# Residual stack: gated FFN, time mixing, mixture of experts, flow attention

A Trainium2 kernel in raw Bass, and a series of changes to it. Each change is traced through the code, then its result is given.

The activations stay in the SBUF buffer `X`, and four stages (`ffn0`, `mixing`, `experts`, `flow`) work through them in chunks of `CH` = 512 tokens, each four tiles of 128. One call of `step` serves up to three chunks: `lead` prepares chunk i + 1, `mid` computes chunk i and `lag` merges chunk i - 1 back into `X`. The tensor engine multiplies and transposes into eight PSUM banks, the scalar engine normalises and applies activations, the vector engine combines and adds to `X`, and GPSIMD forms the low halves of split operands. In `experts` the inner loop over `u` runs through `NU` hidden blocks, and the lead and lag work is hung on chosen values of `u`. Order between engines comes from counting semaphores, whose targets in `experts` are mostly computed from the chunk index and `u`.

## The inputs

The reference program's inputs, by name, type and shape:

~~~text
L0_attn_x: float32 [4, 1024, 128]
L0_attn_time_decay: float32 [1, 1, 128]
L0_attn_time_first: float32 [1, 1, 128]
L0_attn_time_mix_k: float32 [1, 1, 128]
L0_attn_time_mix_v: float32 [1, 1, 128]
L0_attn_time_mix_r: float32 [1, 1, 128]
L0_attn_Wk: float32 [128, 128]
L0_attn_Wv: float32 [128, 128]
L0_attn_Wr: float32 [128, 128]
L0_attn_Wo: float32 [128, 128]
L0_ffn_w_gate: int32 [384, 128]
L0_ffn_w_up: int32 [384, 128]
L0_ffn_w_down: int32 [128, 384]
L1_attn_Wq: float32 [128, 128]
L1_attn_bq: float32 [128]
L1_attn_Wk: float32 [128, 128]
L1_attn_bk: float32 [128]
L1_attn_Wv: float32 [128, 128]
L1_attn_bv: float32 [128]
L1_attn_Wo: float32 [128, 128]
L1_attn_bo: float32 [128]
L1_ffn_ln_gamma: float32 [128]
L1_ffn_ln_beta: float32 [128]
L1_ffn_abel_w: float32 [128, 128]
L1_ffn_abel_b: float32 [128]
L1_ffn_moe_gate_w: float32 [128, 8]
L1_ffn_moe_gate_b: float32 [8]
L1_ffn_ew1: float32 [8, 128, 256]
L1_ffn_eb1: float32 [8, 256]
L1_ffn_ew2: float32 [8, 256, 128]
L1_ffn_eb2: float32 [8, 128]
L1_ffn_gens: float32 [3, 128, 128]
L1_ffn_gc_w: float32 [256, 1]
L1_ffn_gc_b: float32 [1]
~~~

## The kernel

This version passes the check below. Parts that the changes do not touch are left out, as marked.

~~~python
from contextlib import ExitStack
import concourse.bass as bass
from concourse import mybir
ALU = mybir.AluOpType
ACT = mybir.ActivationFunctionType
F32 = mybir.dt.float32
F16 = mybir.dt.float16
I32 = mybir.dt.int32
U32 = mybir.dt.uint32
AX = mybir.AxisListType
RMAX = bass.bass_isa.ReduceOp.max
P = 128
TILES = 4
CH = P * TILES
LN_EPS = 1e-5
FLOW_EPS = 1e-6
QSCALE = 1.0 / 127.0
WS = 64.0
TAYLOR = 10
SQUARINGS = 16
HEADS = 16
HD = P // HEADS
SKEW = 5
MM1_BANK = (0, 1, 2, 0, 1, 2, 0, 1, 2, 0, 1, 2, 0, 1, 2, 1)
FAR = -1e38
def bank_free(u):
# ... lines 27 to 29 left out
    return 1 + max(v for v, b in enumerate(MM1_BANK) if b == MM1_BANK[u]) - len(MM1_BANK)
def after(eng, sem, count):
    if isinstance(count, int) and count <= 0:
        return
    eng.wait_ge(sem, count)
# ... lines 35 to 42 left out
    def at(self, chunk):
        self.base, self.n = self.per_chunk * chunk, 0
    def link(self, instruction, wait=None):
        instruction.then_inc(self.sem, 1)
        self.n += 1
        if wait:
            wait(self.eng, self.sem, self.base + self.n)
        else:
            self.eng.wait_ge(self.sem, self.base + self.n)
# ... lines 52 to 79 left out
def macaron_kernel(nc, ins, out):
    B, T, C = ins["L0_attn_x"].shape
    TOK = B * T
    NCH = TOK // CH
    NT = TOK // P
    HB = ins["L0_ffn_w_gate"].shape[0] // P
    E, _, EH = ins["L1_ffn_ew1"].shape
    EB = EH // P
    NU = E * EB
    NROT = ins["L1_ffn_gens"].shape[0]
    assert C == P and T == 2 * CH and NCH % 2 == 0 and NU % 8 == 0 and HB == 3
    ctx = ExitStack()
    with ctx:
        ctx.enter_context(nc.allow_non_contiguous_dma(reason="small vectors and permuted rows of weights"))
        def sb(name, shape, dt=F32):
            return ctx.enter_context(nc.sbuf_tensor(name, shape, dt))
        def sem(name):
            return ctx.enter_context(nc.semaphore(name))
        bank = [ctx.enter_context(nc.psum_tensor(f"bank{i}", [P, CH], F32)) for i in range(8)]
        X = sb("X", [P, NT * P])
# ... lines 100 to 319 left out
        LN = Semaphores()
# ... lines 321 to 325 left out
        FF = Semaphores()
# ... lines 327 to 339 left out
        TM = Semaphores()
# ... lines 341 to 360 left out
        MO = Semaphores()
# ... lines 362 to 390 left out
        FL = Semaphores()
# ... lines 392 to 411 left out
        N_CONST = 10
        N_MOE = 13
        N_FLOW = 4 + 2 + 1 + 2 * (2 * HD - 1)
        CREDIT = 1
# ... lines 416 to 434 left out
        stored = ctx.enter_context(nc.semaphore("stored"))
# ... lines 436 to 494 left out
        def _(pool):
# ... lines 496 to 528 left out
                def link(instruction):
                    norm_chain.link(instruction)
# ... lines 531 to 546 left out
            def ffn0(S, first, number):
                norm(number)
                def step(i, p, lead, mid, lag):
                    if mid:
                        for j in range(HB):
                            u = HB * p + j
                            pool.wait_ge(S.hhi, HB * i + j + 1)
                            pool.tensor_tensor(f0.hlo[:, u, :], f0.h[:, u % 2, :], f0.hhi[:, u, :],
                                               ALU.subtract).then_inc(S.hlo, 1)
                pipeline(pool, first, NCH, step)
            def mixing(S, first, number):
                norm(number)
                pool.wait_ge(S.init, 1)
                def step(i, p, lead, mid, lag):
                    o = p * CH
                    if mid:
                        pool.wait_ge(S.arg_q, i + 1)
                        pool.tensor_tensor(tm.arg[:, 2, :], tm.PM[:, o:o + CH], tm.q, ALU.subtract)\
                            .then_inc(S.arg3, 1)
                    if lead:
                        n = (1 - p) * CH
                        pool.wait_ge(S.xn, i + 2)
                        pool.tensor_tensor(tm.D, tm.XN[:, 1 + n:1 + n + CH], tm.XN[:, n:n + CH],
                                           ALU.subtract).then_inc(S.d, 1)
                    if mid:
                        pool.wait_ge(S.ex, 4 * i + 4)
                        pool.wait_ge(S.scans, 2 * i + 2)
                        pool.tensor_tensor(tm.n1, tm.ex[:, 2, :], tm.SA[:, o:o + CH], ALU.mult)\
                            .then_inc(S.n12, 1)
                        pool.tensor_tensor(tm.n2, tm.ex[:, 2, :], tm.SB[:, o:o + CH], ALU.mult)\
                            .then_inc(S.n12, 1)
                pipeline(pool, first, NCH, step)
            def experts(S, first, number):
                norm(number, twice=True)
                def step(i, p, lead, mid, lag):
                    def low(u):
                        pool.wait_ge(S.hhi, NU * i + u + 1)
                        pool.tensor_tensor(mo.hlo[:, u % 8, :], mo.hw[:, u % 4, :], mo.hhi[:, u % 8, :],
                                           ALU.subtract).then_inc(S.hlo, 1)
                    for u in range(NU):
                        if mid:
                            low(u)
                pipeline(pool, first, NCH, step)
            def flow(S, first, number):
# ... lines 591 to 594 left out
                def step(i, p, lead, mid, lag):
                    if mid:
                        pool.wait_ge(S.sig, 2 * i + 2)
                        pool.tensor_tensor(fl.NK, fl.k, fl.NRM[:, p, :], ALU.mult).then_inc(S.nqk, 1)
                        pool.tensor_tensor(fl.NQ, fl.q, fl.NRM[:, p, :], ALU.mult).then_inc(S.nqk, 1)
                    for o in range(HD):
                        if lag:
                            pool.wait_ge(S.s, HD * (i - 1) + o + 1)
                            after(pool, S.out, HD * (i - 1) + max(o - 3, 0) + CREDIT)
                            pool.tensor_tensor(fl.pd[:, o % 4, :], fl.S[:, o, :], fl.qq[:, 1 - p, :],
                                               ALU.mult).then_inc(S.pd, 1)
# ... lines 606 to 609 left out
        def _(act):
            A = act.activation
            def setup():
# ... lines 613 to 622 left out
                act.wait_ge(S0.w_moe, 16 * N_MOE)
                A(ew1hi[:, :, :], sm.ew1, ACT.Copy, scale=WS).then_inc(S0.e1hi, 1)
                A(abhi[:, :], sm.ab, ACT.Copy, scale=WS).then_inc(S0.e1hi, 1)
                act.wait_ge(S0.rtp, 1)
                A(sm.rotT.rearrange("p a b -> p (a b)"), bank[7][:, 0:NROT * P], ACT.Copy).then_inc(S0.pair, 1)
# ... lines 628 to 630 left out
                A(sm.R, bank[7][:, 0:P], ACT.Copy).then_inc(S0.r, 1)
                act.wait_ge(S0.small, 1)
                for n in range(2):
                    A(sm.eb2T[:, n, :], bank[4][:, 0:E], ACT.Copy).then_inc(S0.eb2T, 1)
                for g in range(NU // TILES):
                    act.wait_ge(S0.ft, g + 1)
                    A(sm.blkT.rearrange("p a b -> p (a b)"), bank[0][:, :], ACT.Copy).then_inc(S0.fT, 1)
                    act.wait_ge(S0.fm, g + 1)
                    A(ew2hi[:, TILES * g:TILES * g + TILES, :].rearrange("p a b -> p (a b)"), bank[1][:, :],
                      ACT.Copy, scale=WS).then_inc(S0.fhi, 1)
                act.wait_ge(S0.fm, NU // TILES + 1)
                A(ebhi[:, :], bank[2][0:2 * E, 0:P], ACT.Copy, scale=WS).then_inc(S0.fhi, 1)
            def normalise(z, zp, c, sem, first, number, scale, bias):
                if isinstance(c, int) and c < first + 2:
                    act.wait_ge(LN.rstd, 2 * number - (c == first))
                for t in range(TILES):
                    tile = (c - first) * TILES + t
                    last = A(z[:, zp, t * P:(t + 1) * P], X[:, bass.ds((c - first) * CH + t * P, P)], ACT.Identity,
                             bias=bias[:, bass.ds(tile, 1)], scale=scale[:, bass.ds(tile, 1)])
                last.then_inc(sem, 1)
            def ffn0(S, first, number):
                def step(i, p, lead, mid, lag):
                    def low(j):
                        act.wait_ge(S.h, HB * i + j + 1)
                        A(f0.hhi[:, HB * p + j, :], f0.h[:, (HB * p + j) % 2, :], ACT.Copy).then_inc(S.hhi, 1)
                    for j in range(HB):
                        if mid:
                            act.wait_ge(S.gu, HB * i + j + 1)
                            A(f0.sg[:, (HB * p + j) % 2, :], bank[1 + (HB * p + j) % 2][:, :], ACT.Silu,
                              scale=QSCALE).then_inc(S.sg, 1)
                        if lead and j == 0:
                            normalise(f0.z, 1 - p, i + 1, S.z, first, number, rstd, nbias)
                        if mid and j:
                            low(j - 1)
                        if lag and j == 1:
                            act.wait_ge(S.down_mm, i)
                            A(f0.y, bank[5][:, :], ACT.Copy).then_inc(S.y, 1)
                    if lead:
                        act.wait_ge(S.tr, i + 2)
                        A(f0.xhi[:, 1 - p, :], bank[0][:, :], ACT.Copy).then_inc(S.xhi, 1)
                    if mid:
                        low(HB - 1)
                pipeline(act, first, NCH, step)
            def mixing(S, first, number):
                def step(i, p, lead, mid, lag):
                    if mid:
                        o = p * CH
                        act.wait_ge(S.args, 3 * i + 1)
                        A(tm.ex[:, 0, :], tm.arg[:, 0, :], ACT.Exp).then_inc(S.ex, 1)
                        act.wait_ge(S.args, 3 * i + 2)
                        A(tm.ex[:, 1, :], tm.arg[:, 1, :], ACT.Exp).then_inc(S.ex, 1)
                        act.wait_ge(S.args, 3 * i + 3)
                        A(tm.ex[:, 3, :], tm.arg[:, 3, :], ACT.Exp).then_inc(S.ex, 1)
                        act.wait_ge(S.arg3, i + 1)
                        A(tm.ex[:, 2, :], tm.arg[:, 2, :], ACT.Exp).then_inc(S.ex, 1)
                    if lead:
                        normalise(tm.z, 1 - p, i + 1, S.z, first, number, rstd, nbias)
                        act.wait_ge(S.tr, i + 2)
                        n = 1 + (1 - p) * CH
                        A(tm.XN[:, n:n + CH], bank[0][:, :], ACT.Copy).then_inc(S.xn, 1)
                    if mid:
                        act.wait_ge(S.kv, 3 * i + 3)
                        A(tm.sr, bank[3 + 3 * p][:, :], ACT.Sigmoid).then_inc(S.sr, 1)
                        act.wait_ge(S.den, i + 1)
                        A(tm.lnd, tm.den, ACT.Ln).then_inc(S.dex, 1)
                        act.wait_ge(S.dex, 2 * i + 1)
                        A(tm.r0, tm.lnd, ACT.Exp, scale=-1.0).then_inc(S.dex, 1)
                pipeline(act, first, NCH, step)
            def experts(S, first, number):
                def step(i, p, lead, mid, lag):
                    def high(c, u):
                        act.wait_ge(S.hw, NU * c + u + 1)
                        after(act, S.mm2, NU * c + u - 7)
                        A(mo.hhi[:, u % 8, :], mo.hw[:, u % 4, :], ACT.Copy).then_inc(S.hhi, 1)
                    for u in range(NU):
                        if mid:
                            act.wait_ge(S.mm1, NU * i + u + 1)
                            after(act, S.hw, NU * i + u - 3)
                            A(mo.hf[:, u % 4, :], bank[MM1_BANK[u]][:, :], ACT.Gelu, scale=1.0 / WS,
                              bias=eb1[:, u:u + 1]).then_inc(S.gelu, 1)
                            if u:
                                high(i, u - 1)
                        if lead and u == 1:
                            normalise(mo.z2, 1 - p, i + 1, S.z, first, number, rr, nbias2)
                        if lead and u == 5:
                            act.wait_ge(S.tr, i + 2)
                            A(mo.xn, bank[6][:, :], ACT.Identity, scale=gamma[:, :], bias=beta[:, :])\
                                .then_inc(S.xn, 1)
                        if lag and u == 8:
                            act.wait_ge(S.gate, i)
                            A(mo.tg, bank[6][:, :], ACT.Tanh, scale=0.5, bias=gcbh[:, :]).then_inc(S.tg, 1)
                        if lead and u == 11:
                            act.wait_ge(S.dtop, i + 2)
                            A(mo.th, mo.dtop, ACT.Tanh, scale=0.5).then_inc(S.th, 1)
                        if lead and u == NU - 1:
                            act.wait_ge(S.abel_mm, i + 2)
                            A(mo.ab[:, 1 - p, :], bank[7][:, :], ACT.Gelu, scale=1.0 / WS, bias=abel_b[:, :])\
                                .then_inc(S.abel, 1)
                    if mid:
                        high(i, NU - 1)
                pipeline(act, first, NCH, step)
            def flow(S, first, number):
                def step(i, p, lead, mid, lag):
                    if mid:
                        for n, dst in enumerate((fl.q, fl.k)):
                            act.wait_ge(S.qk, 2 * i + n + 1)
                            after(act, S.kcqq, 2 * i)
                            A(dst, bank[1 + n][:, :], ACT.Sigmoid, bias=fb[:, n:n + 1]).then_inc(S.sig, 1)
                        for n in range(2):
                            act.wait_ge(S.den, 4 * i + n + 1)
                            A(fl.lnd[:, n, :], bank[3 + n][:, :], ACT.Ln).then_inc(S.lnr, 1)
                        for n in range(2):
                            act.wait_ge(S.lnr, 4 * i + n + 1)
                            A(fl.r[:, n, :], fl.lnd[:, n, :], ACT.Exp, scale=-1.0).then_inc(S.lnr, 1)
                    if lead:
                        normalise(fl.z, 1 - p, i + 1, S.z, first, number, rstd, nbias)
                        act.wait_ge(S.tr, i + 2)
                        after(act, S.v, HD * i)
                        A(fl.xn[:, 1 - p, :], bank[0][:, :], ACT.Copy).then_inc(S.xn, 1)
                    if mid:
                        act.wait_ge(S.c12, 2 * i + 1)
                        A(fl.sa, fl.c[:, 0, :], ACT.Sigmoid, scale=-1.0).then_inc(S.sa_cs, 1)
                        act.wait_ge(S.c12, 2 * i + 2)
                        A(fl.cs, fl.c[:, 1, :], ACT.Exp, scale=-1.0).then_inc(S.sa_cs, 1)
                pipeline(act, first, NCH, step)
            setup()
            stages(act, ffn0, mixing, experts, flow)
        @block.vector
        def _(dve):
            TS, TT, STT = dve.tensor_scalar, dve.tensor_tensor, dve.scalar_tensor_tensor
            flat = "p a b -> p (a b)"
            def setup():
# ... lines 763 to 772 left out
                for k in range(3):
                    dve.wait_ge(S0.f0hi, k + 1)
                    TT(f0lo[:, k, :], bank[k][:, 0:HB * P], f0hi[:, k, :], ALU.subtract).then_inc(S0.f0lo, 1)
                dve.wait_ge(S0.norm, 1)
                for r in range(NROT):
# ... lines 778 to 823 left out
                for g in range(NU // TILES):
                    dve.wait_ge(S0.fhi, g + 1)
                    STT(out=ew2lo[:, TILES * g:TILES * g + TILES, :].rearrange(flat), in0=bank[1][:, :], scalar=WS,
                        in1=ew2hi[:, TILES * g:TILES * g + TILES, :].rearrange(flat), op0=ALU.mult,
                        op1=ALU.subtract).then_inc(S0.flo, 1)
                dve.wait_ge(S0.fhi, NU // TILES + 1)
                STT(out=eblo[:, :], in0=bank[2][0:2 * E, 0:P], scalar=WS, in1=ebhi[:, :], op0=ALU.mult,
                    op1=ALU.subtract).then_inc(S0.flo, 1)
            def tile_stats(c):
                for t in range(TILES):
# ... lines 834 to 836 left out
            def variances(number):
                dve.wait_ge(LN.bn, NCH * number)
                col = lambda k: stats[:, :, k:k + 1].rearrange("p t o -> p (t o)")
                link = norm_chain.link
                TT(veps[:, :], col(1), col(4), ALU.subtract).then_inc(LN.dve, 1)
                TT(var[:, :], col(2), col(5), ALU.add).then_inc(LN.dve, 1)
                norm_chain.n += 2
# ... lines 844 to 849 left out
            def add_to_x(c, first, in0, scalar, sem):
                xc = X[:, bass.ds((c - first) * CH, CH)]
                STT(out=xc, in0=in0, scalar=scalar, in1=xc, op0=ALU.mult, op1=ALU.add).then_inc(sem, 1)
            def finish_x(c, first, in0, scalar, sem, count):
                add_to_x(c, first, in0, scalar, sem)
                wait_apart(dve, sem, count)
                tile_stats(c - first)
            def ffn0(S, first, number):
# ... lines 858 to 860 left out
                def step(i, p, lead, mid, lag):
                    if mid:
                        for j in range(HB):
                            u = (HB * p + j) % 2
                            dve.wait_ge(S.sg, HB * i + j + 1)
                            after(dve, S.hlo, HB * i + j - 1)
                            STT(out=f0.h[:, u, :], in0=bank[3 + u][:, :], scalar=QSCALE, in1=f0.sg[:, u, :],
                                op0=ALU.mult, op1=ALU.mult).then_inc(S.h, 1)
                    if lead:
                        dve.wait_ge(S.xhi, i + 2)
                        TT(f0.xlo[:, 1 - p, :], bank[0][:, :], f0.xhi[:, 1 - p, :], ALU.subtract)\
                            .then_inc(S.xlo, 1)
                    if lag:
                        dve.wait_ge(S.down, i)
                        finish_x(i - 1, first, bank[7][:, :], 0.5 * QSCALE, S.x, i + CREDIT)
                pipeline(dve, first, NCH, step)
            def mixing(S, first, number):
# ... lines 878 to 886 left out
                def step(i, p, lead, mid, lag):
                    o = p * CH
                    if mid:
                        own.at(i)
                    if mid:
                        k, v = bank[2 + 3 * p - 1][:, :], bank[2 + 3 * p][:, :]
                        before, now = slice(o, o + CH), slice(o + 1, o + 1 + CH)
                        dve.wait_ge(S.kv, 3 * i + 1)
                        own.link(dve.tensor_tensor_scan(tm.PM[:, now], w.to_broadcast([P, CH]), k,
                                                        tm.PM[:, o:o + 1] if p else FAR, ALU.add, ALU.max))
                        STT(out=tm.q, in0=k, scalar=u, in1=tm.PM[:, before], op0=ALU.add, op1=ALU.max)\
                            .then_inc(S.arg_q, 1)
                        STT(out=tm.arg[:, 0, :], in0=tm.PM[:, before], scalar=w, in1=tm.PM[:, now], op0=ALU.add,
                            op1=ALU.subtract).then_inc(S.args, 1)
                        TT(tm.arg[:, 1, :], k, tm.PM[:, now], ALU.subtract).then_inc(S.args, 1)
                        dve.wait_ge(S.arg_q, i + 1)
                        STT(out=tm.arg[:, 3, :], in0=k, scalar=u, in1=tm.q, op0=ALU.add, op1=ALU.subtract)\
                            .then_inc(S.args, 1)
                    if lag:
                        dve.wait_ge(S.out, i)
                        finish_x(i - 1, first, bank[7][:, :], -1.0, S.x, i + CREDIT)
                    if mid:
                        dve.wait_ge(S.kv, 3 * i + 2)
                        dve.wait_ge(S.ex, 4 * i + 2)
                        own.link(TT(tm.f2v, tm.ex[:, 1, :], v, ALU.mult))
                        dve.tensor_tensor_scan(tm.SB[:, now], tm.ex[:, 0, :], tm.ex[:, 1, :],
                                               tm.SB[:, o:o + 1] if p else 0.0, ALU.mult, ALU.add)\
                           .then_inc(S.scans, 1)
                        dve.tensor_tensor_scan(tm.SA[:, now], tm.ex[:, 0, :], tm.f2v,
                                               tm.SA[:, o:o + 1] if p else 0.0, ALU.mult, ALU.add)\
                           .then_inc(S.scans, 1)
                        dve.wait_ge(S.ex, 4 * i + 3)
                        own.link(TT(tm.e2v, tm.ex[:, 3, :], v, ALU.mult))
                    if lead:
                        n = (1 - p) * CH
                        dve.wait_ge(S.d, i + 2)
                        for m, dst in enumerate((tm.xk, tm.xv, tm.xr)):
                            after(dve, S.kv, 3 * i + m + 1)
                            STT(out=dst, in0=tm.D, scalar=mix(m), in1=tm.XN[:, n:n + CH], op0=ALU.mult,
                                op1=ALU.add).then_inc(S.xkvr, 1)
                    if mid:
                        dve.wait_ge(S.n12, 2 * i + 2)
                        TT(tm.den, tm.n2, tm.ex[:, 3, :], ALU.add).then_inc(S.den, 1)
                        own.link(TT(tm.num, tm.n1, tm.e2v, ALU.add))
                        dve.wait_ge(S.dex, 2 * i + 2)
                        dve.wait_ge(S.den, i + 1)
                        own.link(TT(tm.t, tm.den, tm.r0, ALU.mult))
                        own.link(STT(out=tm.t, in0=tm.t, scalar=2.0, in1=tm.r0, op0=ALU.subtract, op1=ALU.mult))
                        own.link(TT(tm.num, tm.num, tm.t, ALU.mult))
                        dve.wait_ge(S.sr, i + 1)
                        own.close()
                        TT(tm.y[:, p, :], tm.num, tm.sr, ALU.mult).then_inc(S.y, 1)
                pipeline(dve, first, NCH, step)
            def experts(S, first, number):
                variances(number)
                own = Chain(dve, S.own, 12)
                def step(i, p, lead, mid, lag):
                    n = 1 - p
                    for u in range(NU):
                        if mid:
                            dve.wait_ge(S.gelu, NU * i + u + 1)
                            dve.wait_ge(S.wb, E * i + u // EB + 1)
                            after(dve, S.hlo, NU * i + u - 3)
                            TT(mo.hw[:, u % 4, :], mo.hf[:, u % 4, :], bank[3 + (u // EB) % 2][:, :], ALU.mult)\
                                .then_inc(S.hw, 1)
                        if lag and u == 5:
                            dve.wait_ge(S.mm2, NU * i)
                            STT(out=mo.dm, in0=bank[5][:, :], scalar=1.0 / WS, in1=mo.ab[:, n, :],
                                op0=ALU.mult, op1=ALU.subtract).then_inc(S.dm, 1)
                        if lead and u == 6:
                            dve.wait_ge(S.xn, i + 2)
                            dve.tensor_copy(mo.xhi[:, n, :], mo.xn).then_inc(S.xhi, 1)
                            dve.wait_ge(S.xhi, i + 2)
                            TT(mo.xlo[:, n, :], mo.xn, mo.xhi[:, n, :], ALU.subtract).then_inc(S.xlo, 1)
                        if lead and u == 7:
                            dve.wait_ge(S.z, i + 2)
                            if isinstance(i, int) and i < first + 1:
                                dve.wait_ge(LN.rstd, 2 * number - (i + 1 == first))
                            for t in range(TILES):
                                tile = X[:, bass.ds((i + 1 - first) * CH + t * P, P)]
                                c = bass.ds((i + 1 - first) * TILES + t, 1)
                                last = TS(tile, tile, keep[:, c], shift[:, c], ALU.mult, ALU.add)
                            last.then_inc(S.zadd, 1)
                        if lag and u == 9:
                            dve.wait_ge(S.tg, i)
                            own_t = STT(out=mo.m, in0=mo.tg, scalar=1.0, in1=mo.dm, op0=ALU.add, op1=ALU.mult)
                            own_t.then_inc(S.m, 1)
                            dve.wait_ge(S.m, i)
                            STT(out=mo.r, in0=mo.m, scalar=0.5, in1=mo.ab[:, n, :], op0=ALU.mult, op1=ALU.add)\
                                .then_inc(S.r, 1)
                        if lead and u == 10:
                            own.at(i + 1)
                            dve.wait_ge(S.logits, i + 2)
                            own.link(TT(mo.lgs, bank[7][:, 0:TILES * E].rearrange("p (t e) -> p t e", e=E),
                                        gate_b4[:, :, :], ALU.add), wait_apart)
                            for t in range(TILES):
                                last = dve.max(mo.top[:, t, :], mo.lgs[:, t, :])
                            own.link(last)
                            TT(mo.dtop.rearrange("p (t o) -> p t o", o=1), mo.top[:, :, 0:1], mo.top[:, :, 1:2],
                               ALU.subtract).then_inc(S.dtop, 1)
                            for t in range(TILES):
                                last = dve.max_index(mo.topi[:, t, :], mo.top[:, t, :], mo.lgs[:, t, :])
                            own.link(last)
                            own.link(dve.tensor_copy(mo.topf, mo.topi))
                            for m in range(2):
                                own.link(TT(mo.eq[:, m, :, :], iota8[:, :, :],
                                            mo.topf[:, :, m:m + 1].to_broadcast([P, TILES, E]), ALU.is_equal))
                        if lead and u == 12:
                            dve.wait_ge(S.th, i + 2)
                            own.link(TS(mo.w12[:, 0, :], mo.th, 0.5, 0.5, ALU.mult, ALU.add))
                            own.link(TS(mo.w12[:, 1, :], mo.th, -0.5, 0.5, ALU.mult, ALU.add))
                            for m in range(2):
                                wm = mo.w12[:, m, :].rearrange("p (t o) -> p t o", o=1)
                                own.link(TT(mo.eq[:, m, :, :], mo.eq[:, m, :, :],
                                            wm.to_broadcast([P, TILES, E]), ALU.mult))
                            own.link(TT(mo.wd, mo.eq[:, 0, :, :], mo.eq[:, 1, :, :], ALU.add))
                            own.link(dve.tensor_copy(mo.wp[:, :, 0:E], mo.wd))
                            own.close()
                            TT(mo.wp[:, :, E:2 * E], mo.wd, mo.wp[:, :, 0:E], ALU.subtract).then_inc(S.wpair, 1)
                        if lag and u == 13:
                            dve.wait_ge(S.rT, i)
                            dve.wait_ge(S.zadd, i)
                            if first == 0:
                                finish_x(i - 1, first, bank[6][:, :], 0.5, S.x, i)
                            else:
                                add_to_x(i - 1, first, bank[6][:, :], 0.5, S.x)
                        if lead and u == 14:
                            dve.wait_ge(S.wpT, i + 2)
                            dve.tensor_copy(mo.wT[:, n, :], bank[7][0:2 * E, 0:CH // 2].bitcast(F16))\
                               .then_inc(S.wT, 1)
                pipeline(dve, first, NCH, step)
            def flow(S, first, number):
                variances(number)
                own = Chain(dve, S.own, 13)
                dve.wait_ge(S0.nrm, 1)
                dve.reciprocal(fl.INV, fl.NRM).then_inc(S.inv, 1)
                dve.wait_ge(S.inv, 1)
                for n, sem in enumerate((S.x, S.kv, S.out)):
                    dve.memset(spare[:, 1 + n:2 + n], 0.0).then_inc(sem, CREDIT)
# ... lines 1026 to 1029 left out
                def step(i, p, lead, mid, lag):
                    n = 1 - p
                    def turn(o):
# ... lines 1033 to 1035 left out
                        dve.wait_ge(S.v, g + 1)
                        STT(out=fl.kv[:, o % 2, :], in0=bank[5 + o % 2][:, :], scalar=bvR[:, o:o + 1],
                            in1=fl.kc[:, n, :], op0=ALU.add, op1=ALU.mult).then_inc(S.kv, 1)
                        dve.wait_ge(S.kv, g + 1 + CREDIT)
# ... lines 1040 to 1044 left out
                    if mid:
# ... lines 1046 to 1048 left out
                        own.link(running(fl.Cq, fl.q, p, FLOW_EPS))
                        STT(out=fl.pr[:, 0, :], in0=fl.q, scalar=FLOW_EPS, in1=fl.Ck, op0=ALU.add,
                            op1=ALU.mult).then_inc(S.pr, 1)
                        STT(out=fl.pr[:, 1, :], in0=fl.k, scalar=FLOW_EPS, in1=fl.Cq, op0=ALU.add,
                            op1=ALU.mult).then_inc(S.pr, 1)
                    if mid:
                        for m in range(2):
                            dve.wait_ge(S.lnr, 4 * i + 3 + m)
                            own.link(TT(fl.t, bank[3 + m][:, :], fl.r[:, m, :], ALU.mult))
                            own.link(STT(out=fl.rd[:, m, :], in0=fl.t, scalar=2.0, in1=fl.r[:, m, :],
                                         op0=ALU.subtract, op1=ALU.mult))
                        dve.wait_ge(S.nqk, 2 * i + 2)
# ... lines 1061 to 1099 left out
        def _(pe):
            mm, tr = pe.matmul, pe.transpose
            def three(dst, whi, wlo, xhi, xlo, start=True, stop=True):
                mm(dst, whi, xhi, start=start, stop=False, skip_group_check=True)
                mm(dst, whi, xlo, start=False, stop=False, skip_group_check=True)
                return mm(dst, wlo, xhi, start=False, stop=stop, skip_group_check=True)
            def setup():
# ... lines 1107 to 1159 left out
                mm(bank[2][0:2 * E, 0:P], sm.eb2T.rearrange("p a b -> p (a b)"), sm.R, start=True, stop=True)\
                    .then_inc(S0.fm, 1)
            def turn_chunk(z, zp, sem_z, value, sem_out, to=0):
                pe.wait_ge(sem_z, value)
                for t in range(TILES):
                    last = tr(bank[to][:, t * P:(t + 1) * P], z[:, zp, t * P:(t + 1) * P], ident[:, :])
                last.then_inc(sem_out, 1)
            def ffn0(S, first, number):
                def step(i, p, lead, mid, lag):
                    for j in range(HB):
                        if mid:
                            if j == 0:
                                pe.wait_ge(S.xlo, i + 1)
                            b = (HB * p + j) % 2
                            after(pe, S.h, HB * i + j - 1)
                            cols = slice(j * P, (j + 1) * P)
                            for k, dst in ((0, bank[1 + b]), (1, bank[3 + b])):
                                last = three(dst[:, :], f0hi[:, k, cols], f0lo[:, k, cols], f0.xhi[:, p, :],
                                             f0.xlo[:, p, :])
                            last.then_inc(S.gu, 1)
                        if lag and j == 0:
                            pe.wait_ge(S.hlo, HB * i)
                            for m in range(HB):
                                u = HB * (1 - p) + m
                                w = slice(m * P, (m + 1) * P)
                                last = three(bank[5][:, :], f0hi[:, 2, w], f0lo[:, 2, w], f0.hhi[:, u, :],
                                             f0.hlo[:, u, :], start=(m == 0), stop=(m == HB - 1))
                            last.then_inc(S.down_mm, 1)
                    if lead:
                        turn_chunk(f0.z, 1 - p, S.z, i + 2, S.tr)
                    if lag:
                        pe.wait_ge(S.y, i)
                        after(pe, S.x, i - 1 + CREDIT)
                        for t in range(TILES):
                            tok = slice(t * P, (t + 1) * P)
                            last = tr(bank[7][:, tok], f0.y[:, tok], ident[:, :])
                        last.then_inc(S.down, 1)
                pipeline(pe, first, NCH, step)
            def mixing(S, first, number):
                def step(i, p, lead, mid, lag):
                    if mid:
                        for m, x in enumerate((tm.xk, tm.xv, tm.xr)):
                            pe.wait_ge(S.xkvr, 3 * i + m + 1)
                            mm(bank[1 + 3 * p + m][:, :], waT[:, m, :], x, start=True, stop=True)\
                                .then_inc(S.kv, 1)
                    if lag:
                        pe.wait_ge(S.y, i)
                        after(pe, S.x, i - 1 + CREDIT)
                        for t in range(TILES):
                            tok = slice(t * P, (t + 1) * P)
                            last = mm(bank[7][:, tok], tm.y[:, 1 - p, tok], waT[:, 3, :], start=True, stop=True)
                        last.then_inc(S.out, 1)
                    if lead:
                        turn_chunk(tm.z, 1 - p, S.z, i + 2, S.tr)
                pipeline(pe, first, NCH, step)
            def experts(S, first, number):
                def step(i, p, lead, mid, lag):
                    n = 1 - p
                    def second(c, cp, u):
                        pe.wait_ge(S.hlo, NU * c + u + 1)
                        if u == 0:
                            after(pe, S.dm, c)
                            mm(bank[5][:, :], ebhi[:, :], mo.wT[:, cp, :], start=True, stop=False,
                               skip_group_check=True)
                            mm(bank[5][:, :], eblo[:, :], mo.wT[:, cp, :], start=False, stop=False,
                               skip_group_check=True)
                        three(bank[5][:, :], ew2hi[:, u, :], ew2lo[:, u, :], mo.hhi[:, u % 8, :],
                              mo.hlo[:, u % 8, :], start=False, stop=(u == NU - 1)).then_inc(S.mm2, 1)
                    for u in range(NU):
                        if mid:
                            if u == 0:
                                pe.wait_ge(S.xlo, i + 1)
                            if u % EB == 0:
                                e = u // EB
                                if e == 0:
                                    pe.wait_ge(S.wT, i + 1)
                                after(pe, S.hw, NU * i + EB * (e - 1))
                                mm(bank[3 + e % 2][:, :], sel[:, e, :], mo.wT[:, p, :], start=True, stop=True)\
                                    .then_inc(S.wb, 1)
                            after(pe, S.gelu, NU * i + bank_free(u))
                            three(bank[MM1_BANK[u]][:, :], ew1hi[:, u, :], ew1lo[:, u, :], mo.xhi[:, p, :],
                                  mo.xlo[:, p, :]).then_inc(S.mm1, 1)
                        if lag and u < SKEW - 1:
                            for v in range(NU - SKEW + u, NU - SKEW + u + (2 if u == SKEW - 2 else 1)):
                                second(i - 1, n, v)
                        if mid and u >= SKEW:
                            second(i, p, u - SKEW)
                        if lead and u == 4:
                            turn_chunk(mo.z2, n, S.z, i + 2, S.tr, 6)
                        if lag and u == 7:
                            pe.wait_ge(S.dm, i)
                            if lead:
                                pe.wait_ge(S.xn, i + 2)
                            mm(bank[6][:, :], gc12w[:, :], mo.ab[:, n, :], start=True, stop=False)
                            mm(bank[6][:, :], gc2w[:, :], mo.dm, start=False, stop=True).then_inc(S.gate, 1)
                        if lead and u == 8:
                            pe.wait_ge(S.xn, i + 2)
                            after(pe, S.abel, i + 1)
                            for t in range(TILES):
                                last = mm(bank[7][:, t * E:(t + 1) * E], mo.xn[:, t * P:(t + 1) * P], gate_w[:, :],
                                          start=True, stop=True)
                            last.then_inc(S.logits, 1)
                        if lag and u == 11:
                            pe.wait_ge(S.r, i)
                            for t in range(TILES):
                                tok = slice(t * P, (t + 1) * P)
                                last = tr(bank[6][:, tok], mo.r[:, tok], ident[:, :])
                            last.then_inc(S.rT, 1)
                        if lead and u == 13:
                            pe.wait_ge(S.wpair, i + 2)
                            turned = bank[7][0:2 * E, 0:CH // 2].bitcast(F16)
                            for t in range(TILES):
                                last = tr(turned[:, t * P:(t + 1) * P], mo.wp[:, t, :], ident16[:, :])
                            last.then_inc(S.wpT, 1)
                        if lead and u == NU - 1:
                            pe.wait_ge(S.wT, i + 2)
                            pe.wait_ge(S.xlo, i + 2)
                            three(bank[7][:, :], abhi[:, :], ablo[:, :], mo.xhi[:, n, :], mo.xlo[:, n, :])\
                                .then_inc(S.abel_mm, 1)
                pipeline(pe, first, NCH, step)
            def flow(S, first, number):
                def step(i, p, lead, mid, lag):
                    def turned_v(o):
                        after(pe, S.kv, HD * (i - 1) + max(o - 1, 0) + CREDIT)
                        mm(bank[5 + o % 2][:, :], WvR[:, o, :], fl.xn[:, 1 - p, :], start=True, stop=True)\
                            .then_inc(S.v, 1)
                    def project(o):
                        pe.wait_ge(S.pd, HD * (i - 1) + o + 1)
                        if o == 0:
                            after(pe, S.x, i - 1 + CREDIT)
                        for t in range(TILES):
                            tok = slice(t * P, (t + 1) * P)
                            if o == 0:
                                mm(bank[7][:, tok], ones[:, :], bo[:, :], start=(t == 0), stop=False,
                                   skip_group_check=True)
                            last = mm(bank[7][:, tok], fl.pd[:, o % 4, tok], WoR[:, o, :], start=False,
                                      stop=(o == HD - 1), skip_group_check=True)
                        last.then_inc(S.out, 1)
                    def sums(first, count):
                        for m in range(2):
                            pe.wait_ge(S.pr, count + m)
                            mm(bank[3 + m][:, :], blockones[:, :], fl.pr[:, m, :], start=True, stop=True)\
                                .then_inc(S.den, 1)
                    if lag:
                        turned_v(0)
                        turned_v(1)
                    if mid:
                        pe.wait_ge(S.xn, i + 1)
                        after(pe, S.sig, 2 * i)
                        for m in range(2):
                            mm(bank[1 + m][:, :], fw[:, m, :], fl.xn[:, p, :], start=True, stop=True)\
                                .then_inc(S.qk, 1)
                        sums(0, 4 * i + 1)
                    if lag:
                        for o in (2, 3):
                            turned_v(o)
                        project(0)
                    if lead:
                        turn_chunk(fl.z, 1 - p, S.z, i + 2, S.tr)
                    if mid:
                        sums(1, 4 * i + 3)
                    if lag:
                        for o in range(4, HD):
                            turned_v(o)
                            project(o - 3)
                        for o in range(HD - 3, HD):
                            project(o)
# ... lines 1327 to 1329 left out
_INS = ["L0_attn_x", "L0_attn_time_decay", "L0_attn_time_first", "L0_attn_time_mix_k", "L0_attn_time_mix_v",
# ... lines 1331 to 1335 left out
def kernel(**inputs):
# ... lines 1337 to 1342 left out
    for name in _INS:
        a = _np.ascontiguousarray(inputs[name])
        arrays[f"in_{name}_dram"] = a
        args[name] = nc.dram_tensor(f"in_{name}_dram", a.shape, _mybir.dt.from_np(a.dtype), kind="ExternalInput").ap()
    shape = tuple(inputs["L0_attn_x"].shape)
    out = nc.dram_tensor("out_0_dram", shape, _mybir.dt.float32, kind="ExternalOutput").ap()
# ... lines 1349 to 1352 left out
~~~

## The check

Each version is built for the chip and then run in the instruction-level simulator with its race detector on. The run must end, and the outputs must be finite and agree with the reference within bounds. A version can fail by a data race (a PSUM bank conflict among them), a semaphore race, a deadlock, NaN or inf, wrong values, a read of memory that it has not written, or a refusal by the build. The simulator fills memory that was never written with NaN and refuses most reads of bytes that still belong to an earlier tile.

## Change 1, to the kernel above

This one passes the check and is taken as given; a later change starts from it.

~~~diff
--- before.py
+++ after.py
@@ -640,10 +640,10 @@
                       ACT.Copy, scale=WS).then_inc(S0.fhi, 1)
                 act.wait_ge(S0.fm, NU // TILES + 1)
                 A(ebhi[:, :], bank[2][0:2 * E, 0:P], ACT.Copy, scale=WS).then_inc(S0.fhi, 1)
-            def normalise(z, zp, c, sem, first, number, scale, bias):
-                if isinstance(c, int) and c < first + 2:
+            def normalise(z, zp, c, sem, first, number, scale, bias, tiles=range(TILES)):
+                if tiles[0] == 0 and isinstance(c, int) and c < first + 2:
                     act.wait_ge(LN.rstd, 2 * number - (c == first))
-                for t in range(TILES):
+                for t in tiles:
                     tile = (c - first) * TILES + t
                     last = A(z[:, zp, t * P:(t + 1) * P], X[:, bass.ds((c - first) * CH + t * P, P)], ACT.Identity,
                              bias=bias[:, bass.ds(tile, 1)], scale=scale[:, bass.ds(tile, 1)])
~~~

## Change 2, on top of change 1

~~~diff
--- before.py
+++ after.py
@@ -716,15 +716,15 @@
                             act.wait_ge(S.tr, i + 2)
                             A(mo.xn, bank[6][:, :], ACT.Identity, scale=gamma[:, :], bias=beta[:, :])\
                                 .then_inc(S.xn, 1)
-                        if lag and u == 8:
+                        if lag and u == 9:
                             act.wait_ge(S.gate, i)
                             A(mo.tg, bank[6][:, :], ACT.Tanh, scale=0.5, bias=gcbh[:, :]).then_inc(S.tg, 1)
-                        if lead and u == 11:
+                        if lead and u == 10:
                             act.wait_ge(S.dtop, i + 2)
                             A(mo.th, mo.dtop, ACT.Tanh, scale=0.5).then_inc(S.th, 1)
                         if lead and u == NU - 1:
                             act.wait_ge(S.abel_mm, i + 2)
-                            A(mo.ab[:, 1 - p, :], bank[7][:, :], ACT.Gelu, scale=1.0 / WS, bias=abel_b[:, :])\
+                            A(mo.ab[:, 1 - p, :], bank[6][:, :], ACT.Gelu, scale=1.0 / WS, bias=abel_b[:, :])\
                                 .then_inc(S.abel, 1)
                     if mid:
                         high(i, NU - 1)
@@ -943,16 +943,16 @@
                 def step(i, p, lead, mid, lag):
                     n = 1 - p
                     for u in range(NU):
+                        if lag and u == 4:
+                            dve.wait_ge(S.mm2, NU * i)
+                            STT(out=mo.dm, in0=bank[5][:, :], scalar=1.0 / WS, in1=mo.ab[:, n, :],
+                                op0=ALU.mult, op1=ALU.subtract).then_inc(S.dm, 1)
                         if mid:
                             dve.wait_ge(S.gelu, NU * i + u + 1)
                             dve.wait_ge(S.wb, E * i + u // EB + 1)
                             after(dve, S.hlo, NU * i + u - 3)
                             TT(mo.hw[:, u % 4, :], mo.hf[:, u % 4, :], bank[3 + (u // EB) % 2][:, :], ALU.mult)\
                                 .then_inc(S.hw, 1)
-                        if lag and u == 5:
-                            dve.wait_ge(S.mm2, NU * i)
-                            STT(out=mo.dm, in0=bank[5][:, :], scalar=1.0 / WS, in1=mo.ab[:, n, :],
-                                op0=ALU.mult, op1=ALU.subtract).then_inc(S.dm, 1)
                         if lead and u == 6:
                             dve.wait_ge(S.xn, i + 2)
                             dve.tensor_copy(mo.xhi[:, n, :], mo.xn).then_inc(S.xhi, 1)
@@ -967,14 +967,14 @@
                                 c = bass.ds((i + 1 - first) * TILES + t, 1)
                                 last = TS(tile, tile, keep[:, c], shift[:, c], ALU.mult, ALU.add)
                             last.then_inc(S.zadd, 1)
-                        if lag and u == 9:
+                        if lag and u == 10:
                             dve.wait_ge(S.tg, i)
                             own_t = STT(out=mo.m, in0=mo.tg, scalar=1.0, in1=mo.dm, op0=ALU.add, op1=ALU.mult)
                             own_t.then_inc(S.m, 1)
                             dve.wait_ge(S.m, i)
                             STT(out=mo.r, in0=mo.m, scalar=0.5, in1=mo.ab[:, n, :], op0=ALU.mult, op1=ALU.add)\
                                 .then_inc(S.r, 1)
-                        if lead and u == 10:
+                        if lead and u == 8:
                             own.at(i + 1)
                             dve.wait_ge(S.logits, i + 2)
                             own.link(TT(mo.lgs, bank[7][:, 0:TILES * E].rearrange("p (t e) -> p t e", e=E),
@@ -991,7 +991,7 @@
                             for m in range(2):
                                 own.link(TT(mo.eq[:, m, :, :], iota8[:, :, :],
                                             mo.topf[:, :, m:m + 1].to_broadcast([P, TILES, E]), ALU.is_equal))
-                        if lead and u == 12:
+                        if lead and u == 11:
                             dve.wait_ge(S.th, i + 2)
                             own.link(TS(mo.w12[:, 0, :], mo.th, 0.5, 0.5, ALU.mult, ALU.add))
                             own.link(TS(mo.w12[:, 1, :], mo.th, -0.5, 0.5, ALU.mult, ALU.add))
@@ -1010,7 +1010,7 @@
                                 finish_x(i - 1, first, bank[6][:, :], 0.5, S.x, i)
                             else:
                                 add_to_x(i - 1, first, bank[6][:, :], 0.5, S.x)
-                        if lead and u == 14:
+                        if lead and u == 13:
                             dve.wait_ge(S.wpT, i + 2)
                             dve.tensor_copy(mo.wT[:, n, :], bank[7][0:2 * E, 0:CH // 2].bitcast(F16))\
                                .then_inc(S.wT, 1)
@@ -1245,21 +1245,21 @@
                         if mid and u >= SKEW:
                             second(i, p, u - SKEW)
                         if lead and u == 4:
+                            after(pe, S.abel, i + 1)
                             turn_chunk(mo.z2, n, S.z, i + 2, S.tr, 6)
-                        if lag and u == 7:
+                        if lag and u == 8:
                             pe.wait_ge(S.dm, i)
                             if lead:
                                 pe.wait_ge(S.xn, i + 2)
                             mm(bank[6][:, :], gc12w[:, :], mo.ab[:, n, :], start=True, stop=False)
                             mm(bank[6][:, :], gc2w[:, :], mo.dm, start=False, stop=True).then_inc(S.gate, 1)
-                        if lead and u == 8:
+                        if lead and u == 7:
                             pe.wait_ge(S.xn, i + 2)
-                            after(pe, S.abel, i + 1)
                             for t in range(TILES):
                                 last = mm(bank[7][:, t * E:(t + 1) * E], mo.xn[:, t * P:(t + 1) * P], gate_w[:, :],
                                           start=True, stop=True)
                             last.then_inc(S.logits, 1)
-                        if lag and u == 11:
+                        if lag and u == 12:
                             pe.wait_ge(S.r, i)
                             for t in range(TILES):
                                 tok = slice(t * P, (t + 1) * P)
@@ -1272,9 +1272,10 @@
                                 last = tr(turned[:, t * P:(t + 1) * P], mo.wp[:, t, :], ident16[:, :])
                             last.then_inc(S.wpT, 1)
                         if lead and u == NU - 1:
-                            pe.wait_ge(S.wT, i + 2)
+                            if lag:
+                                pe.wait_ge(S.x, i)
                             pe.wait_ge(S.xlo, i + 2)
-                            three(bank[7][:, :], abhi[:, :], ablo[:, :], mo.xhi[:, n, :], mo.xlo[:, n, :])\
+                            three(bank[6][:, :], abhi[:, :], ablo[:, :], mo.xhi[:, n, :], mo.xlo[:, n, :])\
                                 .then_inc(S.abel_mm, 1)
                 pipeline(pe, first, NCH, step)
             def flow(S, first, number):
~~~

The change reschedules gating and merging steps of `experts` on three engines, moves the `mo.ab` product to `bank[6]`, and replaces several waits. Two things are to be checked: whether every `pe` write to `bank[6]` follows the last read of its previous contents, and whether the logits write to `bank[7]`, now without the `S.abel` wait, follows the copy into `mo.wT` that reads that bank.

`pe` writes `bank[6]` at four values of `u`. At `u == 4`, `after(pe, S.abel, i + 1)` follows the Gelu that read chunk i's product. At `u == 8`, `S.xn` at i + 2 follows the read into `mo.xn`. Without `lead`, `S.dm` covers it: VectorE's FIFO puts that step after its earlier `bank[6]` reads, and its `S.mm2` wait needs `high(i - 1, NU - 1)`, queued on ScalarE's strict FIFO behind chunk i's Gelu. At `u == 12`, `S.r` follows the Tanh through `S.tg`. At `u == NU - 1`, `S.x` at i follows the merge of `mo.r`; without `lag`, `S.xn` was awaited at `u == 7`.

In `experts`, `bank[7]` now holds only logits and turned `mo.wp`. Chunk i's copy into `mo.wT` raises `S.wT` to i + 1, and `pe` waits for that at `u == 0`, before the logits of `u == 7`. The turned write waits for `S.wpair`, after the logits were read.

Each new wait looks backwards, `S.wpT` to `pe` at the same `u`: last `second` of chunk i - 1 at 3, `mo.dm` 4; logits 7, `S.dtop` 8; gate 8, Tanh 9 and 10; vector steps 10 and 11; `pe` 12 and 13; vector steps 13, `S.x` awaited at `NU - 1`.

Verdict: it passes the check.

Result: the version passed the check.

## Change 3, on top of change 2

~~~diff
--- before.py
+++ after.py
@@ -647,7 +647,8 @@
                     tile = (c - first) * TILES + t
                     last = A(z[:, zp, t * P:(t + 1) * P], X[:, bass.ds((c - first) * CH + t * P, P)], ACT.Identity,
                              bias=bias[:, bass.ds(tile, 1)], scale=scale[:, bass.ds(tile, 1)])
-                last.then_inc(sem, 1)
+                if tiles[-1] == TILES - 1:
+                    last.then_inc(sem, 1)
             def ffn0(S, first, number):
                 def step(i, p, lead, mid, lag):
                     def low(j):
@@ -710,8 +711,8 @@
                               bias=eb1[:, u:u + 1]).then_inc(S.gelu, 1)
                             if u:
                                 high(i, u - 1)
-                        if lead and u == 1:
-                            normalise(mo.z2, 1 - p, i + 1, S.z, first, number, rr, nbias2)
+                        if lead and u < TILES:
+                            normalise(mo.z2, 1 - p, i + 1, S.z, first, number, rr, nbias2, [u])
                         if lead and u == 5:
                             act.wait_ge(S.tr, i + 2)
                             A(mo.xn, bank[6][:, :], ACT.Identity, scale=gamma[:, :], bias=beta[:, :])\
~~~

The change splits the `normalise` call of `experts` into one tile per `u` below `TILES`, with `sem` incremented only by the call that handles the last tile. Two things are to be checked: whether `S.z` rises once per chunk, only after all four tiles of `mo.z2` are written, and whether `act` can reach the fourth tile without needing work that `pe` issues after its `S.z` wait.

`act` now handles tile `u` for `u` = 0 to 3 through `[u]`. Only the call with `[3]` meets `tiles[-1] == TILES - 1`, so `S.z` rises once per chunk; the default `range(TILES)` also ends in 3, so other stages still increment once. ScalarE's queue is strict FIFO, so the increment follows tiles 0 to 2, and the `LN.rstd` wait stands before tile 0. `turn_chunk` on `pe` and the rewrite of `X` at `u == 7` both wait for `S.z` at i + 2, hence for all four tiles.

To reach tile 3, `act` needs `S.mm1` up to `NU * i + 4`, which `pe` issues at `u` = 0 to 3, before its `S.z` wait at `u == 4`. It also needs `S.hw` up to `NU * i + 3` for `high(i, 2)`. Those vector products rest on Gelus already issued, on `S.hlo` counts of chunk i - 1 and on `S.wb`, raised before the same `u`'s `mm1`. The `S.mm2` count in `high(i, 2)` is `NU * i - 5`, met by `second` for block 10 of chunk i - 1 in the step before.

The `pe` work before `u == 4` waits for earlier chunks' results or earlier Gelus, never for this `S.z`, so no circle forms.

Verdict: it passes the check.

Result: the version passed the check.

## Change 4, to the kernel above

~~~diff
--- before.py
+++ after.py
@@ -949,10 +949,6 @@
                             after(dve, S.hlo, NU * i + u - 3)
                             TT(mo.hw[:, u % 4, :], mo.hf[:, u % 4, :], bank[3 + (u // EB) % 2][:, :], ALU.mult)\
                                 .then_inc(S.hw, 1)
-                        if lag and u == 5:
-                            dve.wait_ge(S.mm2, NU * i)
-                            STT(out=mo.dm, in0=bank[5][:, :], scalar=1.0 / WS, in1=mo.ab[:, n, :],
-                                op0=ALU.mult, op1=ALU.subtract).then_inc(S.dm, 1)
                         if lead and u == 6:
                             dve.wait_ge(S.xn, i + 2)
                             dve.tensor_copy(mo.xhi[:, n, :], mo.xn).then_inc(S.xhi, 1)
@@ -967,7 +963,7 @@
                                 c = bass.ds((i + 1 - first) * TILES + t, 1)
                                 last = TS(tile, tile, keep[:, c], shift[:, c], ALU.mult, ALU.add)
                             last.then_inc(S.zadd, 1)
-                        if lag and u == 9:
+                        if lag and u == 10:
                             dve.wait_ge(S.tg, i)
                             own_t = STT(out=mo.m, in0=mo.tg, scalar=1.0, in1=mo.dm, op0=ALU.add, op1=ALU.mult)
                             own_t.then_inc(S.m, 1)
~~~

The change deletes the vector instruction in `experts` that writes `mo.dm` and increments `S.dm`, and moves the step computing `mo.m` and `mo.r` from `u == 9` to `u == 10`. Two things are to be checked: whether the step's `S.tg` wait can be met before `pe` needs `S.r`, and whether every reader of `mo.dm` and waiter on `S.dm` has a producer for its chunk.

`pe` waits for `S.r` at `u == 11`. The vector engine's moved step stands at `u == 10`, after a product that needs nothing `pe` issues later than `mm1` of `u` = 10. `S.tg` is raised by `act` at `u == 8` once `S.gate` arrives, and `pe` raises `S.gate` at `u == 7`. The move keeps this order, but `S.gate` itself stands behind `pe.wait_ge(S.dm, i)`.

The deleted STT was the only writer of `mo.dm` and the only increment of `S.dm`, which therefore stays 0. For chunk 0, `after(pe, S.dm, c)` returns at once because the count is 0. In step 1, `SKEW` = 5 makes `pe` call `second(1, p, 0)` at `u == 5`, where it must see `S.dm` at 1 before the `ebhi` matmul. It stops there, before the gate's wait at `u == 7` and before anything reads the unwritten `mo.dm`.

`mm1` of `u` = 6 is then never issued. `act` waits for `S.mm1` at `NU + 7`, so `high(1, 5)` never runs. The vector engine waits for `S.gelu` at `NU + 7` and GPSIMD for `S.hhi` at `NU + 6`. Nothing moves again.

Verdict: it deadlocks.

Result: the version deadlocked.

~~~text
DeadlockException: Deadlock detected!
simulate(): machine quiescent with 16 timeline(s) still parked — deadlock:
  The program has branches, so an instruction said to be still to come may never run.
  Core 0: PE is stuck at I-7678 (Matmult, kernel.py:1218): moe_dm (Sem203) is 0 and must be >= 1. Nothing found on this core adds to it.
  Core 0: PL is stuck at I-517 (TensorTensor, kernel.py:584): moe_hhi (Sem200) is 21 and must be >= 22. ACT I-1980 (Activation, kernel.py:704) adds 1 on each pass of its loop, and ACT is stuck in that loop at I-2090; 111 more instructions would add to it.
  Core 0: SP is stuck at I-9452 (FusedRegOps, just before kernel.py:491): moe_x (Sem183) is 0 and must be >= 9. DVE I-4904 (TensorScalarPtr, kernel.py:852) would add 1, but comes 79 instructions after I-4710, where DVE is stuck; 7 more instructions wo
~~~
